# A change to a kernel

A Trainium2 kernel in Tile for eight cores. Each change is traced through the code before it is run; then its result is given, and at the end why.

## The inputs

From the reference program:

~~~python
kernel_name = 'mk_conv_attn_hybrid_d2_conv_nchw256_r2_5ba38e'
~~~

The reference program's inputs, by name, type and shape, before any split over the cores:

~~~text
x: bfloat16 [2, 128, 32, 32]
L0_conv_wq: bfloat16 [128, 128]
L0_conv_bq: bfloat16 [128]
L0_conv_wk: bfloat16 [128, 128]
L0_conv_bk: bfloat16 [128]
L0_conv_wv: bfloat16 [128, 128]
L0_conv_bv: bfloat16 [128]
L0_conv_gamma: bfloat16 [128]
L0_conv_beta: bfloat16 [128]
L1_attn_Wqkv: bfloat16 [128, 3072]
L1_attn_bqkv: bfloat16 [3072]
L1_attn_W0: bfloat16 [1024, 128]
L1_attn_b0: bfloat16 [128]
L1_ffn_Wr: bfloat16 [128, 8]
L1_ffn_br: bfloat16 [8]
L1_ffn_W1: bfloat16 [8, 128, 256]
L1_ffn_b1: bfloat16 [8, 256]
L1_ffn_W2: bfloat16 [8, 256, 128]
L1_ffn_b2: bfloat16 [8, 128]
L1_ffn_gamma: bfloat16 [128]
L1_ffn_beta: bfloat16 [128]
~~~

## The kernel

This version passes the check below. Parts that the changes do not touch are left out, as marked.

~~~python
from contextlib import ExitStack
import numpy as np
import ml_dtypes
import concourse.bass as bass
from concourse import mybir
F32 = mybir.dt.float32
BF = mybir.dt.bfloat16
F16 = mybir.dt.float16
AX = mybir.AxisListType
ALU = mybir.AluOpType
ACT = mybir.ActivationFunctionType
GROUPS = [list(range(8))]
SCALE = 128 ** -0.5
# ... lines 14 to 27 left out
    return mask.astype(ml_dtypes.bfloat16)
def spans(base, third):
    r0 = -(-(base - third) // 3)
    r1 = (base + 1023 - third) // 3
    return r0, r1 - r0 + 1, 3 * r0 + third - base
def gather(tc, dst, src):
    with tc.collective(replica_groups=GROUPS, shared_outs=[dst], sems=1) as cc:
        inc = cc.remote_dma_broadcast_einops(dst, src, remote_sem=cc.sems[0], repeat="R p f -> S p R f")
        cc.wait_inc(cc.sems[0], inc, acquire=[dst])
def kernel(tc, ins, outs):
    nc = tc.nc
    ET = mybir.EngineType
    pid = nc.partition_id()
    qb = pid % 4
    img = pid // 4
    t_mask = nc.inline_tensor(conv_mask(), name="t_mask")
    tab_np = np.concatenate(
        [
            np.eye(128, dtype=np.float32),
            np.kron(np.eye(32), np.full((4, 4), 0.25)).astype(np.float32),
            np.eye(128).astype(ml_dtypes.bfloat16).view(np.float32),
            np.eye(128, dtype=np.float16).view(np.float32),
        ],
        axis=1,
    )
    t_tab = nc.inline_tensor(tab_np, name="t_tab")
    cls = np.zeros((3, 384), np.float16)
    cls[(1 + np.arange(384)) % 3, np.arange(384)] = 1
    t_cls = nc.inline_tensor(cls, name="t_cls")
    two = np.kron(np.eye(2), np.ones((1, 256))).astype(ml_dtypes.bfloat16)
    t_two = nc.inline_tensor(two, name="t_two")
# ... lines 59 to 68 stand in the diff
            return pss.tile([128, 2048], dt, name=name, tag="s")
        def small(name, dt=F32):
            return psm.tile([128, 512 if dt is F32 else 1024], dt, name=name, tag="m")
        xt = cst.tile([128, 1024], BF, name="xt")
        xv = ins["x"][0].rearrange("c h w -> c (h w)")
        nc.sync.dma_start(out=xt[:, 0:512], in_=xv[:, 0:512])
        nc.scalar.dma_start(out=xt[:, 512:1024], in_=xv[:, 512:1024])
        wq = cst.tile([128, 128], BF, name="wq")
        wk = cst.tile([128, 128], BF, name="wk")
# ... lines 78 to 96 stand in the diff
        wqkv = cst.tile([128, 3, 128, 8], BF, name="wqkv")
        nc.sync.dma_start(out=wqkv[:].rearrange("c t d h -> c (t d h)"), in_=ins["L1_attn_Wqkv"][:, :])
        bqkv = cst.tile([128, 3, 8], BF, name="bqkv")
        nc.sync.dma_start(out=bqkv[:], in_=ins["L1_attn_bqkv"][:].rearrange("(t d h) -> d t h", t=3, h=8))
        w0 = cst.tile([128, 8, 128], BF, name="w0")
        nc.sync.dma_start(out=w0[:], in_=ins["L1_attn_W0"][:, :].rearrange("(d h) o -> d h o", h=8))
        b0b = cst.tile([128, 128], BF, name="b0b")
        nc.sync.dma_start(out=b0b[:], in_=ins["L1_attn_b0"][:].partition_broadcast(128))
        clsm = cst.tile([3, 384], F16, name="clsm")
        nc.sync.dma_start(out=clsm[:], in_=t_cls[:, :])
        w1 = cst.tile([128, 8, 256], BF, name="w1")
        nc.sync.dma_start(out=w1[:], in_=ins["L1_ffn_W1"][:, :, :].rearrange("e d f -> d e f"))
        w2 = cst.tile([128, 8, 2, 128], BF, name="w2")
# ... lines 110 to 117 stand in the diff
        nc.sync.dma_start(out=b2[:], in_=ins["L1_ffn_b2"][:, :])
        wr = cst.tile([128, 8], BF, name="wr")
        nc.sync.dma_start(out=wr[:], in_=ins["L1_ffn_Wr"][:, :])
        brb = cst.tile([128, 8], BF, name="brb")
        nc.sync.dma_start(out=brb[:], in_=ins["L1_ffn_br"][:].partition_broadcast(128))
# ... lines 123 to 132 stand in the diff
        nc.gpsimd.tensor_copy(xqb[:], xt[:, bass.ds(qb * 256, 256)])
        ltm = cst.tile([128, 3, 2048], F16, name="ltm")
        ones16 = cst.tile([128, 1], F16, name="ones16")
        nc.vector.memset(ones16[:], 1.0)
        nc.gpsimd.memset(ltm[:].rearrange("c t m -> c (t m)").bitcast(F32), 0.0)
        wh = cst.tile([128, 3, 128], BF, name="wh")
        nc.gpsimd.tensor_copy(wh[:].unsqueeze(3), wqkv[:, :, :, bass.ds(pid, 1)])
        bh = cst.tile([128, 3], BF, name="bh")
        nc.gpsimd.tensor_copy(bh[:].unsqueeze(2), bqkv[:, :, bass.ds(pid, 1)])
        w0h = cst.tile([128, 128], BF, name="w0h")
# ... lines 143 to 150 stand in the diff
        wv16 = cst.tile([128, 3, 128], F16, name="wv16")
        bw16 = cst.tile([3, 128], F16, name="bw16")
# ... lines 153 to 167 stand in the diff
        mv = cst.tile([128, 2], F32, name="mv")
        nc.vector.bn_aggr(mv[:], st[:].rearrange("p a b -> p (a b)"))
        nc.vector.scalar_tensor_tensor(mv[:, 1:2], mv[:, 0:1], mv[:, 0:1], mv[:, 1:2], ALU.mult, ALU.add)
        gs_ps = small("gs_ps")
        nc.tensor.matmul(gs_ps[:, 0:2], lhsT=grp_t, rhs=mv[:], start=True, stop=True)
        gs = cst.tile([128, 2], F32, name="gs")
        nc.vector.tensor_copy(gs[:], gs_ps[:, 0:2])
        gv = cst.tile([128, 4], F32, name="gv")
        nc.vector.scalar_tensor_tensor(gv[:, 0:1], gs[:, 0:1], gs[:, 0:1], gs[:, 1:2], ALU.mult, ALU.subtract)
        rs = cst.tile([128, 1], F32, name="rs")
        nc.scalar.activation(gv[:, 1:2], gv[:, 0:1], ACT.Ln, bias=eps5[:], scale=-1.0)
        nc.scalar.activation(rs[:], gv[:, 1:2], ACT.Exp, scale=-0.5)
        def masked(t, hf):
            sl = slice(hf * 512, hf * 512 + 512)
            nc.tensor.matmul(s_t[t][:, sl], lhsT=idbf, rhs=mask[:, t, sl], start=True, stop=False)
# ... lines 183 to 228 stand in the diff
            nc.scalar.activation(p16[:, t, :], s_t[t][:], ACT.Exp, bias=sm[:, t, 0:1], accum_out=sm[:, t, 1:2])
        def pdiag(t):
# ... lines 231 to 247 stand in the diff
                    o_ps[t],
                    lhsT=v16[:, kt, :],
                    rhs=pt16[:, t, kt * 128 : kt * 128 + 128],
# ... lines 251 to 280 stand in the diff
        nc.scalar.activation(bq[:, 0:1], bmv[:, 1:2], ACT.Ln, bias=eps5[:])
        nc.scalar.activation(bq[:, 1:2], bq[:, 0:1], ACT.Exp, scale=-0.5)
        nc.vector.tensor_scalar(bq[:, 2:3], bmv[:, 0:1], fc32[:, 0:1], -1.0, ALU.mult, ALU.mult)
# ... lines 284 to 295 stand in the diff
        ls = cst.tile([128, 2, 6], F32, name="ls")
        lmv = cst.tile([128, 2, 2], F32, name="lmv")
        for t in range(2):
            nc.tensor.matmul(xT_ps[t], lhsT=x1[:, t, :], rhs=id32, start=False, stop=True)
        for t in range(2):
            nc.vector.bn_stats(ls[:, t, :], xT_ps[t])
        for t in range(2):
            nc.vector.bn_aggr(lmv[:, t, :], ls[:, t, :])
        lr = cst.tile([128, 2, 2], F32, name="lr")
# ... lines 305 to 357 stand in the diff
        q16 = cst.tile([128, 2, 1024], F16, name="q16")
        k16 = cst.tile([128, 2, 1024], F16, name="k16")
        u16 = cst.tile([128, 4, 4, 128], BF, name="u16")
        md = cst.tile([128, 8, 128], F16, name="md")
        nm = cst.tile([128, 16], F32, name="nm")
        den = cst.tile([128, 16], F32, name="den")
        at = cst.tile([128, 16, 3], F32, name="at")
        dj = cst.tile([128, 128], F16, name="dj")
        pe16 = [cst.tile([128, 1024], F16, name=f"pe16_{i}") for i in range(4)]
        def q_evac(b, t, ps):
            r0, n, n0 = spans(1024 * b, t)
            nc.scalar.activation(q16[:, b, n0 : n0 + 3 * n - 2 : 3], ps[:, 0:n], ACT.Identity, bias=bh32[:, t : t + 1])
        def k_evac(b, t, ps):
# ... lines 371 to 376 stand in the diff
            nc.tensor.matmul(ps[:, 0:n], lhsT=wh[:, t, :], rhs=ltf[:, r0 : r0 + n], start=True, stop=True)
        for t in range(3):
            m0 = (t - 1) % 3
            n = len(range(m0, 2048, 3))
            r0 = 1365 + (1 + m0) // 3
            nc.gpsimd.tensor_copy(ltm[:, t, m0 : m0 + 3 * n - 2 : 3], ltf[:, r0 : r0 + n])
        tiles = [(half, b, b * 8 + 2 * i + half) for half in range(2) for b in range(2) for i in range(4)]
        sc = [None] * 16
        u_ps = [None] * 4
        def score(k):
            _, b, tl = tiles[k]
            lo = (tl - b * 8) * 128
            sc[k] = big(f"sc{k}")
            for hf in range(2):
                sl = slice(hf * 512, hf * 512 + 512)
                nc.tensor.matmul(sc[k][:, sl], lhsT=k16[:, b, lo : lo + 128], rhs=q16[:, b, sl], start=True, stop=True)
        def value(k):
            g, i = k // 4, k % 4
            tl = tiles[k][2]
            if i == 0:
                u_ps[g] = small(f"u_ps{g}")
            dst = u_ps[g][:, i * 128 : i * 128 + 128]
            for t in range(3):
                nc.tensor.matmul(dst, lhsT=ltm[:, t, tl * 128 : tl * 128 + 128], rhs=wv16[:, t, :], start=t == 0, stop=t == 2)
        def vmax2(k):
            nc.vector.tensor_reduce(nm[:, k : k + 1], sc[k][:], axis=AX.X, op=ALU.max, negate=True)
        def exp2(k):
            nc.scalar.activation(pe16[k % 4][:], sc[k][:], ACT.Exp, bias=nm[:, k : k + 1], accum_out=den[:, k : k + 1])
        def own(k):
            _, b, tl = tiles[k]
            lo = (tl - b * 8) * 128
            return pe16[k % 4][:, lo : lo + 128]
        e_ps = [None] * 4
        def pick(k):
            g, i = k // 4, k % 4
            nc.gpsimd.tensor_tensor(md[:, k % 8, :], own(k), id16, ALU.mult)
        def picked(g):
            e_ps[g] = small(f"e_ps{g}")
# ... lines 415 to 425 stand in the diff
            nc.vector.tensor_tensor(at[:, g0 : g0 + 4, 1], e_ps[g][:, 0:4], at[:, g0 : g0 + 4, 0], ALU.mult)
            nc.gpsimd.tensor_tensor(
                send[half][:, b * 4 : b * 4 + 4, :],
                u16[:, g, :, :],
                at[:, g0 : g0 + 4, 1:2].to_broadcast([128, 4, 128]),
                ALU.mult,
            )
        def weigh_last(k):
            nc.vector.reciprocal(at[:, k, 0:1], den[:, k : k + 1])
            nc.vector.scalar_tensor_tensor(dj[:], own(k), 1.0, id16, ALU.mult, ALU.mult, accum_out=at[:, k, 1:2])
        def deliver(k):
            nc.vector.tensor_scalar(
                send[1][:, k - 8, :], u16[:, 3, k - 12, :], at[:, k, 0:1], at[:, k, 1:2], ALU.mult, ALU.mult
            )
        def exchange(half):
            with tc.collective(replica_groups=GROUPS, shared_outs=[recv[half][:]], sems=1) as cc:
                inc = cc.remote_dma_broadcast_einops(
                    recv[half][:], send[half][:], remote_sem=cc.sems[0], rearrange="R p S f -> S p R f"
                )
                cc.wait_inc(cc.sems[0], inc, acquire=[recv[half][:]])
        kk = [big(f"kk{i}") for i in range(3)]
        kp = [kk[i // 2][:, i % 2 * 512 : i % 2 * 512 + 512] for i in range(6)]
        def kproj(i):
            proj(2048 + 1024 * (i // 3), i % 3, kp[i])
        qp = []
        def qproj(i):
            qp.append(small(f"qp{i}"))
            proj(1024 * (i // 3), i % 3, qp[i])
        for i in (0, 1):
            kproj(i)
        qproj(0)
        kproj(2)
# ... lines 458 to 464 stand in the diff
            if i + 2 < 6:
                qproj(i + 2)
            if i == 2:
# ... lines 468 to 481 stand in the diff
            if k in (5, 9, 13):
                picked(k // 4 - 1)
            for j in after.get(k, ()):
# ... lines 485 to 496 stand in the diff
            deliver(k)
        weigh_last(15)
# ... lines 499 to 584 stand in the diff
        for e in range(6):
            expert(e)
            if e == 0:
                nc.vector.tensor_reduce(lg[:], pls[:].rearrange("p (i r) e -> p i e r", i=2), axis=AX.X, op=ALU.add)
                nc.vector.tensor_reduce(rt[:, 0:2], lg[:], axis=AX.X, op=ALU.max)
# ... lines 590 to 629 stand in the diff
            src = w2[:, e, :, :].rearrange("p a b -> p (a b)")
            dst = w2s[:, e, :, :].rearrange("p a b -> p (a b)")
            if e == 2:
                nc.scalar.mul(dst, src, rw[:, 3, e : e + 1])
            elif e == 7:
                nc.gpsimd.tensor_scalar(dst, src, rw[:, 3, e : e + 1], None, ALU.mult)
            else:
                nc.vector.tensor_scalar(dst, src, rw[:, 3, e : e + 1], None, ALU.mult)
        nc.scalar.preload_act_table_set("natural_log_exp_and_others")
        b2j = cst.tile([8, 8], F32, name="b2j")
        b2c = cst.tile([8, 1], F32, name="b2c")
        b2s = cst.tile([8, 128], BF, name="b2s")
        nc.vector.scalar_tensor_tensor(b2j[:], rw[0:8, 3, :], 1.0, tab[0:8, 0:8], ALU.mult, ALU.mult, accum_out=b2c[:])
        nc.vector.tensor_scalar(b2s[:], b2[:], b2c[:], None, ALU.mult)
        lso = cst.tile([128, 2, 6], F32, name="lso")
        lmo = cst.tile([128, 2, 2], F32, name="lmo")
# ... lines 646 to 677 stand in the diff
            )
~~~

## The check

Each version is built for the chip and then run in the instruction-level simulator with its race detector on. The run must end, and the outputs must be finite and agree with the reference within bounds. A version can fail by a data race, a semaphore race, a deadlock, NaN or inf, wrong values, a read of memory that it has not written, or a refusal by the build. The simulator fills memory that was never written with NaN and refuses most reads of bytes that still belong to an earlier tile. Tile gives a tile its slot at its first write; tiles of one tag take their slots in the order in which the code first writes them, while other ready work may be reordered; a deadlock over slots is found when the kernel is built.

## Change 1, to the kernel above

~~~diff
--- before.py
+++ after.py
@@ -59,10 +59,11 @@
     with (
         tc.sbuf_pool(name="cst", bufs=1) as cst,
         tc.manual_schedule(engines={ET.PE, ET.DVE, ET.Activation, ET.Pool}),
+        ExitStack() as rest,
         ExitStack() as banks,
     ):
+        psm = rest.enter_context(tc.psum_pool(name="psm", bufs=2))
         pss = banks.enter_context(tc.psum_pool(name="pss", bufs=3))
-        psm = banks.enter_context(tc.psum_pool(name="psm", bufs=2))
         def big(name):
             return pss.tile([128, 1024], F32, name=name, tag="s")
         def bigh(name, dt):
@@ -78,19 +79,19 @@
         wv = cst.tile([128, 128], BF, name="wv")
         nc.scalar.dma_start(out=wq[:], in_=ins["L0_conv_wq"][:, :])
         nc.scalar.dma_start(out=wk[:], in_=ins["L0_conv_wk"][:, :])
-        nc.scalar.preload_act_table_set("natural_log_exp_and_others")
         tab = cst.tile([128, 384], F32, name="tab")
         nc.sync.dma_start(out=tab[:], in_=t_tab[:, :])
         id32 = tab[:, 0:128]
         grp_t = tab[:, 128:256]
         idbf = tab[:, 256:320].bitcast(BF)
         id16 = tab[:, 320:384].bitcast(F16)
+        nc.scalar.dma_start(out=wv[:], in_=ins["L0_conv_wv"][:, :])
+        nc.scalar.preload_act_table_set("natural_log_exp_and_others")
         mask = cst.tile([128, 2, 1024], BF, name="mask")
         nc.sync.dma_start(
             out=mask[:].rearrange("p t k -> p (t k)"),
             in_=t_mask[bass.ds(qb, 1), :, :].rearrange("o p f -> (o p) f"),
         )
-        nc.sync.dma_start(out=wv[:], in_=ins["L0_conv_wv"][:, :])
         colv = cst.tile([128, 3], BF, name="colv")
         for i, nme in enumerate(("L0_conv_bq", "L0_conv_gamma", "L0_conv_beta")):
             nc.gpsimd.dma_start(out=colv[:, i : i + 1], in_=ins[nme][:].rearrange("(c o) -> c o", o=1))
@@ -110,8 +111,6 @@
         nc.sync.dma_start(out=w2[:], in_=ins["L1_ffn_W2"][:, :, :].rearrange("e (k f) d -> f e k d", k=2))
         b1r = cst.tile([2, 8, 128], BF, name="b1r")
         nc.sync.dma_start(out=b1r[:], in_=ins["L1_ffn_b1"][:, :].rearrange("e (k f) -> k e f", k=2))
-        b1cb = cst.tile([128, 3, 2], BF, name="b1cb")
-        nc.sync.dma_start(out=b1cb[:], in_=ins["L1_ffn_b1"][5:8, :].rearrange("e (k f) -> f e k", k=2))
         twot = cst.tile([2, 512], BF, name="twot")
         nc.sync.dma_start(out=twot[:], in_=t_two[:, :])
         b2 = cst.tile([8, 128], BF, name="b2")
@@ -123,10 +122,16 @@
         fcol = cst.tile([128, 2], BF, name="fcol")
         nc.sync.dma_start(out=fcol[:, 0:1], in_=ins["L1_ffn_gamma"][:].rearrange("(c o) -> c o", o=1))
         nc.sync.dma_start(out=fcol[:, 1:2], in_=ins["L1_ffn_beta"][:].rearrange("(c o) -> c o", o=1))
+        zw = cst.tile([128, 512], BF, name="zw")
+        nc.vector.memset(zw[:], 0.0)
         eps5 = cst.tile([128, 1], F32, name="eps5")
         nc.vector.memset(eps5[:], 1e-5)
         ones32 = cst.tile([128, 1], F32, name="ones32")
         nc.vector.memset(ones32[:], 1.0)
+        cap = cst.tile([128, 8], F32, name="cap")
+        nc.vector.memset(cap[:], 320.0 / 1024.0)
+        one8 = cst.tile([128, 8], F32, name="one8")
+        nc.vector.memset(one8[:], 1.0)
         ones8 = cst.tile([8, 128], BF, name="ones8")
         nc.vector.memset(ones8[:], 1.0)
         xqb = cst.tile([128, 256], BF, name="xqb")
@@ -143,8 +148,8 @@
         nc.gpsimd.tensor_copy(w0h[:].unsqueeze(1), w0[:, bass.ds(pid, 1), :])
         bh32 = cst.tile([128, 3], F32, name="bh32")
         nc.gpsimd.tensor_copy(bh32[:], bh[:])
-        b1c = cst.tile([128, 3, 2], F32, name="b1c")
-        nc.gpsimd.tensor_copy(b1c[:], b1cb[:])
+        bhs = cst.tile([128, 3], F32, name="bhs")
+        nc.gpsimd.tensor_scalar(bhs[:], bh[:], SCALE, None, ALU.mult)
         x1b = cst.tile([128, 2, 128], F32, name="x1b")
         mine = cst.tile([128, 256], F16, name="mine")
         lt = cst.tile([128, 8, 256], F16, name="lt")
@@ -153,15 +158,13 @@
         s_t = [big("s0"), big("s1")]
         def warm(n, dst):
             for _ in range(n):
-                nc.tensor.matmul(dst, lhsT=xt[:, 0:128], rhs=xt[:, 0:512], start=True, stop=True)
+                nc.tensor.matmul(dst, lhsT=zw[:, 0:128], rhs=zw[:], start=True, stop=True)
         def fill(n, dst):
             for _ in range(n):
-                nc.tensor.matmul(dst, lhsT=idbf, rhs=idbf, start=True, stop=True)
-        warm(3, s_t[1][:, 0:512])
+                nc.tensor.matmul(dst, lhsT=zw[:, 0:128], rhs=zw[:, 0:128], start=True, stop=True)
+        warm(8, s_t[1][:, 0:512])
         gt_ps = small("gt_ps")
         nc.tensor.matmul(gt_ps[:, 0:128], lhsT=wq[:], rhs=wk[:], start=True, stop=True)
-        gt32 = cst.tile([128, 128], F32, name="gt32")
-        nc.scalar.copy(gt32[:], gt_ps[:, 0:128])
         st = cst.tile([128, 2, 6], F32, name="st")
         nc.vector.bn_stats(st[:, 0, :], xt[:, 0:512])
         nc.vector.bn_stats(st[:, 1, :], xt[:, 512:1024])
@@ -183,46 +186,53 @@
         bg_ps = small("bg_ps")
         nc.tensor.matmul(bg_ps[:, 0:1], lhsT=wk[:], rhs=colv[:, 0:1], start=True, stop=True)
         bg = cst.tile([128, 2], F32, name="bg")
+        xqn = cst.tile([128, 256], F32, name="xqn")
+        nc.vector.tensor_scalar(xqn[:], xqb[:], gs[:, 0:1], None, ALU.subtract)
         nc.vector.tensor_copy(bg[:, 0:1], bg_ps[:, 0:1])
+        gt32 = cst.tile([128, 128], F32, name="gt32")
+        nc.scalar.mul(gt32[:], gt_ps[:, 0:128], rs[:])
+        nc.vector.tensor_tensor(bg[:, 1:2], bg[:, 0:1], rs[:], ALU.mult)
         warm(2, s_t[1][:, 0:512])
         masked(0, 0)
+        g_ps = [small(f"g_ps{t}")[:, 0:128] for t in range(2)]
+        for t in range(2):
+            nc.tensor.matmul(g_ps[t], lhsT=gt32[:], rhs=xqn[:, t * 128 : t * 128 + 128], start=True, stop=True)
         masked(0, 1)
-        xqn = cst.tile([128, 256], F32, name="xqn")
-        nc.vector.tensor_scalar(xqn[:], xqb[:], gs[:, 0:1], rs[:], ALU.subtract, ALU.mult)
-        g_ps = small("g_ps")
-        nc.tensor.matmul(g_ps[:, 0:256], lhsT=gt32[:], rhs=xqn[:], start=True, stop=True)
-        nc.vector.tensor_tensor(bg[:, 1:2], bg[:, 0:1], rs[:], ALU.mult)
         masked(1, 0)
         masked(1, 1)
-        g_hi = cst.tile([128, 256], F16, name="g_hi")
-        g_lo = cst.tile([128, 256], F16, name="g_lo")
-        gd = cst.tile([128, 256], F32, name="gd")
-        nc.vector.tensor_scalar(g_hi[:], g_ps[:, 0:256], bg[:, 0:1], rs[:], ALU.add, ALU.mult)
-        nc.vector.tensor_scalar(gd[:], g_hi[:], bg[:, 1:2], None, ALU.subtract)
-        nc.vector.scalar_tensor_tensor(g_lo[:], g_ps[:, 0:256], rs[:], gd[:], ALU.mult, ALU.subtract)
-        for g in (g_hi, g_lo):
-            for t in range(2):
-                for hf in range(2):
-                    sl = slice(hf * 512, hf * 512 + 512)
-                    nc.tensor.matmul(
-                        s_t[t][:, sl], lhsT=g[:, t * 128 : t * 128 + 128], rhs=xt[:, sl], start=False, stop=g is g_lo
-                    )
-        wvt_ps = small("wvt_ps", BF)
+        g_hi = cst.tile([128, 2, 128], F16, name="g_hi")
+        g_lo = cst.tile([128, 2, 128], F16, name="g_lo")
+        gd = cst.tile([128, 2, 128], F32, name="gd")
+        nc.vector.tensor_scalar(g_hi[:, 0, :], g_ps[0], bg[:, 0:1], rs[:], ALU.add, ALU.mult)
+        nc.scalar.activation(g_hi[:, 1, :], g_ps[1], ACT.Identity, bias=bg[:, 1:2], scale=rs[:])
+        for t in range(2):
+            nc.vector.tensor_scalar(gd[:, t, :], g_hi[:, t, :], bg[:, 1:2], None, ALU.subtract)
+            nc.vector.scalar_tensor_tensor(g_lo[:, t, :], g_ps[t], rs[:], gd[:, t, :], ALU.mult, ALU.subtract)
+        wvt_ps = bigh("wvt_ps", BF)
         nc.tensor.transpose(wvt_ps[:, 0:128], wv[:], idbf)
         wvr = cst.tile([128, 128], F16, name="wvr")
         nc.scalar.mul(wvr[:], wvt_ps[:, 0:128], rs[:])
+        v16 = cst.tile([128, 8, 128], F16, name="v16")
         v_ps = big("v_ps")
+        def logits(g, t):
+            for hf in range(2):
+                sl = slice(hf * 512, hf * 512 + 512)
+                nc.tensor.matmul(s_t[t][:, sl], lhsT=g[:, t, :], rhs=xt[:, sl], start=False, stop=g is g_lo)
+        logits(g_hi, 0)
+        logits(g_hi, 1)
+        logits(g_lo, 0)
         for kt in range(8):
             nc.tensor.matmul(
                 v_ps[:, kt * 128 : kt * 128 + 128], lhsT=xt[:, kt * 128 : kt * 128 + 128], rhs=wvr[:], start=True, stop=True
             )
-        v16 = cst.tile([128, 8, 128], F16, name="v16")
+        logits(g_lo, 1)
+        nc.scalar.copy(v16[:].rearrange("p a b -> p (a b)"), v_ps[:])
         p16 = cst.tile([128, 2, 1024], F16, name="p16")
         pt16 = cst.tile([128, 2, 1024], F16, name="pt16")
         sm = cst.tile([128, 2, 4], F32, name="sm")
         dg = cst.tile([128, 2, 128], F16, name="dg")
         o_ps = [small(f"o_ps{t}")[:, 0:128] for t in range(2)]
-        pt_ps = [[None, None], [None, None]]
+        pt_ps = [None, None]
         def vmax(t):
             nc.vector.tensor_reduce(sm[:, t, 0:1], s_t[t][:], axis=AX.X, op=ALU.max, negate=True)
         def pexp(t):
@@ -231,17 +241,18 @@
             nc.vector.reciprocal(sm[:, t, 2:3], sm[:, t, 1:2])
             nc.vector.tensor_scalar(dg[:, t, :], id16, sm[:, t, 2:3], None, ALU.mult)
         def ptr(t):
-            for h in range(2):
-                pt_ps[t][h] = big(f"pt_ps{t}{h}")
-                for i in range(4):
-                    kt = h * 4 + i
-                    nc.tensor.matmul(
-                        pt_ps[t][h][:, i * 128 : i * 128 + 128],
-                        lhsT=p16[:, t, kt * 128 : kt * 128 + 128],
-                        rhs=dg[:, t, :],
-                        start=True,
-                        stop=True,
-                    )
+            pt_ps[t] = big(f"pt_ps{t}")
+            for kt in range(8):
+                nc.tensor.matmul(
+                    pt_ps[t][:, kt * 128 : kt * 128 + 128],
+                    lhsT=p16[:, t, kt * 128 : kt * 128 + 128],
+                    rhs=dg[:, t, :],
+                    start=True,
+                    stop=True,
+                )
+        def pt_evac(t):
+            nc.vector.tensor_copy(pt16[:, t, 0:512], pt_ps[t][:, 0:512])
+            nc.scalar.copy(pt16[:, t, 512:1024], pt_ps[t][:, 512:1024])
         def pv(t):
             for kt in range(8):
                 nc.tensor.matmul(
@@ -251,30 +262,60 @@
                     start=kt == 0,
                     stop=kt == 7,
                 )
-        v16f = v16[:].rearrange("p a b -> p (a b)")
         vmax(0)
         vmax(1)
+        whT_ps = bigh("whT_ps", BF)
+        for t in range(3):
+            nc.tensor.transpose(whT_ps[:, t * 128 : t * 128 + 128], wh[:, t, :], idbf)
+        whT = cst.tile([128, 3, 128], BF, name="whT")
+        nc.scalar.copy(whT[:].rearrange("p a b -> p (a b)"), whT_ps[:, 0:384])
         pexp(0)
         pexp(1)
+        wv_ps = big("wv_ps")
+        for t in range(3):
+            nc.tensor.matmul(wv_ps[:, t * 128 : t * 128 + 128], lhsT=whT[:, t, :], rhs=w0h[:], start=True, stop=True)
+        nc.tensor.matmul(wv_ps[0:3, 384:512], lhsT=bh[:], rhs=w0h[:], start=True, stop=True)
         pdiag(0)
-        nc.vector.tensor_copy(v16f[:, 0:512], v_ps[:, 0:512])
-        nc.scalar.copy(v16f[:, 512:1024], v_ps[:, 512:1024])
         ptr(0)
         pdiag(1)
-        nc.vector.tensor_copy(pt16[:, 0, 0:512], pt_ps[0][0][:, 0:512])
-        nc.scalar.copy(pt16[:, 0, 512:1024], pt_ps[0][1][:, 0:512])
+        pt_evac(0)
         ptr(1)
-        nc.vector.tensor_copy(pt16[:, 1, 0:512], pt_ps[1][0][:, 0:512])
-        nc.scalar.copy(pt16[:, 1, 512:1024], pt_ps[1][1][:, 0:512])
+        pt_evac(1)
         pv(0)
         st6 = cst.tile([128, 2, 6], F32, name="st6")
         nc.vector.bn_stats(st6[:, 0, :], o_ps[0])
         pv(1)
         nc.vector.bn_stats(st6[:, 1, :], o_ps[1])
+        nc.scalar.copy(bw16[:], wv_ps[0:3, 384:512])
+        nc.scalar.copy(wv16[:].rearrange("p a b -> p (a b)"), wv_ps[:, 0:384])
         st96 = cst.tile([128, 8, 12], F32, name="st96")
         gather(tc, st96[:], st6[:].rearrange("p a b -> p (a b)"))
+        ones128 = cst.tile([128, 128], F32, name="ones128")
+        nc.vector.memset(ones128[:], 1.0 / 128)
+        wr32 = cst.tile([128, 8], F32, name="wr32")
+        nc.vector.tensor_copy(wr32[:], wr[:])
+        gb32 = cst.tile([128, 2], F32, name="gb32")
+        nc.vector.tensor_copy(gb32[:], fcol[:])
+        br4 = cst.tile([128, 8], F32, name="br4")
+        nc.vector.tensor_scalar(br4[:], brb[:], 0.25, None, ALU.mult)
         fc32 = cst.tile([128, 4], F32, name="fc32")
         nc.vector.tensor_copy(fc32[:, 0:2], colv[:, 1:3])
+        x1 = cst.tile([128, 2, 128], F32, name="x1")
+        xT_ps = [big(f"xT_ps{t}")[:, 0:128] for t in range(2)]
+        for t in range(2):
+            nc.tensor.matmul(xT_ps[t], lhsT=xqb[:, t * 128 : t * 128 + 128], rhs=idbf, start=True, stop=False)
+        bias_ps = big("bias_ps")
+        for i in range(3):
+            nc.tensor.matmul(
+                bias_ps[:, -i % 3 * 128 : -i % 3 * 128 + 128], lhsT=clsm[:, i * 128 : i * 128 + 128], rhs=bw16[:], start=True, stop=True
+            )
+        wm_ps = bias_ps
+        nc.tensor.matmul(wm_ps[:, 512:520], lhsT=ones128[:], rhs=wr32[:], start=True, stop=True)
+        bias_t = cst.tile([128, 6, 128], F16, name="bias_t")
+        nc.scalar.copy(bias_t[:, 0:3, :].rearrange("p a b -> p (a b)"), bias_ps[:, 0:384])
+        nc.gpsimd.tensor_copy(bias_t[:, 3:6, :], bias_t[:, 0:3, :])
+        idle = big("idle")
+        fill(10, idle[:, 0:128])
         bmv = cst.tile([128, 2], F32, name="bmv")
         nc.vector.bn_aggr(bmv[:], st96[:].rearrange("p a b -> p (a b)"))
         bq = cst.tile([128, 3], F32, name="bq")
@@ -284,12 +325,6 @@
         ab = cst.tile([128, 2], F32, name="ab")
         nc.vector.scalar_tensor_tensor(ab[:, 1:2], bq[:, 2:3], bq[:, 1:2], fc32[:, 1:2], ALU.mult, ALU.add)
         nc.vector.tensor_scalar(ab[:, 0:1], bq[:, 1:2], fc32[:, 0:1], None, ALU.mult)
-        x1 = cst.tile([128, 2, 128], F32, name="x1")
-        xT_ps = [big(f"xT_ps{t}")[:, 0:128] for t in range(2)]
-        for t in range(2):
-            nc.tensor.matmul(xT_ps[t], lhsT=xqb[:, t * 128 : t * 128 + 128], rhs=idbf, start=True, stop=False)
-        idle = big("idle")
-        fill(16, idle[:, 0:128])
         nc.scalar.activation(x1[:, 0, :], o_ps[0], ACT.Relu, bias=ab[:, 1:2], scale=ab[:, 0:1])
         nc.vector.tensor_scalar(x1[:, 1, :], o_ps[1], ab[:, 0:1], ab[:, 1:2], ALU.mult, ALU.add)
         nc.vector.tensor_scalar(x1[:, 1, :], x1[:, 1, :], 0.0, None, ALU.max)
@@ -305,53 +340,24 @@
         nc.scalar.activation(lr[:, 0, :], lmv[:, :, 1], ACT.Ln, bias=eps5[:])
         nc.scalar.activation(lr[:, 1, :], lr[:, 0, :], ACT.Exp, scale=-0.5)
         fill(12, idle[:, 0:128])
-        nb = cst.tile([128, 1], F32, name="nb")
         lt16 = cst.tile([128, 2, 128], F16, name="lt16")
-        nc.vector.tensor_scalar(nb[:], lmv[:, 1, 0:1], lr[:, 1, 1:2], -1.0, ALU.mult, ALU.mult)
-        nc.vector.tensor_scalar(lt16[:, 0, :], xT_ps[0], lmv[:, 0, 0:1], lr[:, 1, 0:1], ALU.subtract, ALU.mult)
-        nc.scalar.activation(lt16[:, 1, :], xT_ps[1], ACT.Identity, bias=nb[:], scale=lr[:, 1, 1:2])
-        ltT_ps = [small(f"ltT_ps{t}", F16)[:, 0:128] for t in range(2)]
-        for t in range(2):
-            nc.tensor.transpose(ltT_ps[t], lt16[:, t, :], id16)
+        dl = cst.tile([128, 2, 128], F16, name="dl")
+        for t in range(2):
+            nc.vector.tensor_scalar(lt16[:, t, :], xT_ps[t], lmv[:, t, 0:1], None, ALU.subtract)
+        for t in range(2):
+            nc.scalar.mul(dl[:, t, :], id16, lr[:, 1, t : t + 1])
+        ltT_ps = [small(f"ltT_ps{t}")[:, 0:128] for t in range(2)]
+        for t in range(2):
+            nc.tensor.matmul(ltT_ps[t], lhsT=lt16[:, t, :], rhs=dl[:, t, :], start=True, stop=True)
         nc.vector.tensor_copy(mine[:, 0:128], ltT_ps[0])
         nc.scalar.copy(mine[:, 128:256], ltT_ps[1])
         gather(tc, lt[:], mine[:])
         for t in range(2):
             nc.vector.tensor_tensor(x1b[:, t, :], xT_ps[t], b0b[:], ALU.add)
-        whT_ps = bigh("whT_ps", BF)
-        for t in range(3):
-            nc.tensor.transpose(whT_ps[:, t * 128 : t * 128 + 128], wh[:, t, :], idbf)
-        whT = cst.tile([128, 3, 128], BF, name="whT")
-        nc.scalar.copy(whT[:].rearrange("p a b -> p (a b)"), whT_ps[:, 0:384])
-        warm(2, idle[:, 0:512])
-        wv_ps = big("wv_ps")
-        for t in range(3):
-            nc.tensor.matmul(wv_ps[:, t * 128 : t * 128 + 128], lhsT=whT[:, t, :], rhs=w0h[:], start=True, stop=True)
-        nc.tensor.matmul(wv_ps[0:3, 384:512], lhsT=bh[:], rhs=w0h[:], start=True, stop=True)
-        nc.scalar.copy(bw16[:], wv_ps[0:3, 384:512])
-        nc.scalar.copy(wv16[:].rearrange("p a b -> p (a b)"), wv_ps[:, 0:384])
-        warm(2, idle[:, 0:512])
-        ones128 = cst.tile([128, 128], F32, name="ones128")
-        nc.vector.memset(ones128[:], 1.0 / 128)
-        wr32 = cst.tile([128, 8], F32, name="wr32")
-        nc.vector.tensor_copy(wr32[:], wr[:])
-        wm_ps = big("wm_ps")
-        nc.tensor.matmul(wm_ps[:, 0:8], lhsT=ones128[:], rhs=wr32[:], start=True, stop=True)
         wrm = cst.tile([128, 8], F32, name="wrm")
-        nc.vector.tensor_tensor(wrm[:], wr32[:], wm_ps[:, 0:8], ALU.subtract)
+        nc.vector.tensor_tensor(wrm[:], wr32[:], wm_ps[:, 512:520], ALU.subtract)
         nc.vector.tensor_scalar(wrm[:], wrm[:], 1.0 / 1024, None, ALU.mult)
-        bias_ps = big("bias_ps")
-        for i in range(3):
-            nc.tensor.matmul(
-                bias_ps[:, -i % 3 * 128 : -i % 3 * 128 + 128], lhsT=clsm[:, i * 128 : i * 128 + 128], rhs=bw16[:], start=True, stop=True
-            )
-        bias_t = cst.tile([128, 6, 128], F16, name="bias_t")
-        nc.scalar.copy(bias_t[:, 0:3, :].rearrange("p a b -> p (a b)"), bias_ps[:, 0:384])
-        nc.gpsimd.tensor_copy(bias_t[:, 3:6, :], bias_t[:, 0:3, :])
-        gb32 = cst.tile([128, 2], F32, name="gb32")
-        nc.vector.tensor_copy(gb32[:], fcol[:])
-        br4 = cst.tile([128, 8], F32, name="br4")
-        nc.vector.tensor_scalar(br4[:], brb[:], 0.25, None, ALU.mult)
+        warm(5, idle[:, 0:512])
         ltf = lt[:].rearrange("c r f -> c (r f)")
         send = [cst.tile([128, 8, 128], BF, name=f"send{i}") for i in range(2)]
         recv = [cst.tile([128, 8, 128], BF, name=f"recv{i}") for i in range(2)]
@@ -371,6 +377,11 @@
             r0, n, n0 = spans(2048 + 1024 * b, t)
             nc.vector.tensor_scalar(
                 k16[:, b, n0 : n0 + 3 * n - 2 : 3], ps[:, 0:n], bh32[:, t : t + 1], SCALE, ALU.add, ALU.mult
+            )
+        def ka_evac(b, t, ps):
+            r0, n, n0 = spans(2048 + 1024 * b, t)
+            nc.scalar.activation(
+                k16[:, b, n0 : n0 + 3 * n - 2 : 3], ps[:, 0:n], ACT.Identity, bias=bhs[:, t : t + 1], scale=SCALE
             )
         def proj(base, t, ps):
             r0, n, n0 = spans(base, t)
@@ -415,11 +426,14 @@
             for i in range(4):
                 nc.tensor.matmul(e_ps[g][:, i : i + 1], lhsT=md[:, (4 * g + i) % 8, :], rhs=ones16[:], start=True, stop=True)
         def u_evac(g):
+            c0 = -tiles[4 * g][2] % 3
+            if g == 3:
+                nc.vector.tensor_tensor(
+                    u16[:, g, :, :], u_ps[g][:].rearrange("p (a b) -> p a b", a=4), bias_t[:, c0 : c0 + 4, :], ALU.add
+                )
+                return
             nc.scalar.copy(u16[:, g, :, :].rearrange("p a b -> p (a b)"), u_ps[g][:])
-            c0 = tiles[4 * g][2]
-            nc.gpsimd.tensor_tensor(
-                u16[:, g, :, :], u16[:, g, :, :], bias_t[:, -c0 % 3 : -c0 % 3 + 4, :], ALU.add
-            )
+            nc.gpsimd.tensor_tensor(u16[:, g, :, :], u16[:, g, :, :], bias_t[:, c0 : c0 + 4, :], ALU.add)
         def weigh(g):
             half, b, g0 = g // 2, g % 2, g * 4
             nc.vector.reciprocal(at[:, g0 : g0 + 4, 0], den[:, g0 : g0 + 4])
@@ -458,7 +472,7 @@
         qproj(1)
         for i in (3, 4, 5):
             kproj(i)
-        for i in range(4):
+        for i in (0, 1, 2, 3, 5):
             k_evac(i // 3, i % 3, kp[i])
         for i in range(6):
             q_evac(i // 3, i % 3, qp[i])
@@ -468,14 +482,11 @@
                 score(0)
             if i == 3:
                 score(1)
-        vmax2(0)
-        for i in (4, 5):
-            k_evac(1, i % 3, kp[i])
+        ka_evac(1, 1, kp[4])
         score(2)
         after = {2: (0, 1), 3: (2, 3), 5: (4, 5), 6: (6, 7), 8: (8, 9), 9: (10, 11), 11: (12, 13), 12: (14, 15)}
         for k in range(16):
-            if k > 0:
-                vmax2(k)
+            vmax2(k)
             exp2(k)
             if k < 12:
                 pick(k)
@@ -485,12 +496,14 @@
                 value(j)
             if k + 3 < 16:
                 score(k + 3)
-            if k in (4, 7, 10, 13):
-                u_evac(k // 3 - 1)
+            if k in (4, 7, 10, 15):
+                u_evac({4: 0, 7: 1, 10: 2, 15: 3}[k])
             if k in (6, 10, 14):
                 weigh(k // 4 - 1)
             if k == 10:
                 exchange(0)
+        t2s = [small(f"t2s{t}") for t in range(2)]
+        t2_ps = [t2s[t][:, 0:128] for t in range(2)]
         for k in range(12, 15):
             weigh_last(k)
         for k in range(12, 15):
@@ -499,86 +512,75 @@
         deliver(15)
         exchange(1)
         banks.close()
-        t2 = cst.tile([128, 2, 128], F32, name="t2")
-        xx = cst.tile([128, 2, 128], F32, name="xx")
+        t2T = cst.tile([128, 256], F32, name="t2T")
+        t2Tb = cst.tile([128, 256], F32, name="t2Tb")
+        yc = cst.tile([128, 2, 128], F16, name="yc")
+        dr = cst.tile([128, 2, 128], F16, name="dr")
+        rb = cst.tile([128, 2, 128], F32, name="rb")
+        pc = cst.tile([128, 2, 8], F32, name="pc")
         ls3 = cst.tile([128, 2, 6], F32, name="ls3")
         lm3 = cst.tile([128, 2, 2], F32, name="lm3")
-        t2b = cst.tile([128, 2, 128], BF, name="t2b")
-        lr3b = cst.tile([128, 2], BF, name="lr3b")
         ln3 = cst.tile([128, 2], F32, name="ln3")
-        lr3 = cst.tile([128, 2], F32, name="lr3")
         xxT = cst.tile([128, 256], F16, name="xxT")
-        t2T = cst.tile([128, 256], F32, name="t2T")
-        cs = cst.tile([128, 128], F32, name="cs")
         dmy = cst.tile([1, 1], F32, name="dmy")
         p3 = banks.enter_context(tc.psum_pool(name="p3", bufs=1, reuse_waits="tile"))
         def bank(name, tag, bufs):
             return p3.tile([128, 512], F32, name=name, tag=tag, bufs=bufs)
         h_ps = [None] * 8
         def bias1(e):
-            h_ps[e] = bank(f"h_ps{e}", "h", 5)
+            h_ps[e] = bank(f"h_ps{e}", "h", 4)
             nc.tensor.matmul(h_ps[e][:], lhsT=b1r[:, e, :], rhs=twot[:], start=True, stop=False)
-        t2_ps = [bank(f"t2_ps{t}", "t", 2)[:, 0:128] for t in range(2)]
+        t2T_ps = bank("t2T_ps", "y", 1)
         xxT_ps = bank("xxT_ps", "x", 1)
         def resid(t):
+            sl = slice(t * 128, t * 128 + 128)
             for r in range(8):
                 nc.tensor.matmul(t2_ps[t], lhsT=idbf, rhs=recv[t][:, r, :], start=False, stop=r == 7)
+            for r in range(8):
+                nc.tensor.matmul(t2T_ps[:, sl], lhsT=recv[t][:, r, :], rhs=idbf, start=False, stop=r == 7)
             nc.vector.bn_stats(ls3[:, t, :], t2_ps[t])
-            nc.scalar.copy(t2[:, t, :], t2_ps[t])
             nc.vector.bn_aggr(lm3[:, t, :], ls3[:, t, :])
-            nc.vector.tensor_copy(t2b[:, t, :], t2_ps[t])
+            nc.scalar.copy(t2T[:, sl], t2T_ps[:, sl])
             nc.scalar.activation(ln3[:, t : t + 1], lm3[:, t, 1:2], ACT.Ln, bias=eps5[:])
-            nc.scalar.activation(lr3b[:, t : t + 1], ln3[:, t : t + 1], ACT.Exp, scale=-0.5)
-            nc.scalar.activation(lr3[:, t : t + 1], ln3[:, t : t + 1], ACT.Exp, scale=-0.5)
-            if t == 0:
-                nc.vector.tensor_scalar(xx[:, 0, :], t2[:, 0, :], lm3[:, 0, 0:1], lr3[:, 0:1], ALU.subtract, ALU.mult)
+            nc.vector.tensor_scalar(yc[:, t, :], t2_ps[t], lm3[:, t, 0:1], None, ALU.subtract)
+            nc.scalar.activation(rb[:, t, :], ln3[:, t : t + 1].to_broadcast([128, 128]), ACT.Exp, scale=-0.5)
+            nc.scalar.mul(dr[:, t, :], id16, rb[:, t, 0:1])
+            nc.tensor.matmul(t2s[0][:, 128 + 8 * t : 136 + 8 * t], lhsT=t2T[:, sl], rhs=wrm[:], start=True, stop=True)
+            nc.vector.tensor_copy(pc[:, t, :], t2s[0][:, 128 + 8 * t : 136 + 8 * t])
         for t in range(2):
             nc.tensor.matmul(t2_ps[t], lhsT=id32, rhs=x1b[:, t, :], start=True, stop=False)
+            nc.tensor.matmul(t2T_ps[:, t * 128 : t * 128 + 128], lhsT=x1b[:, t, :], rhs=id32, start=True, stop=False)
         resid(0)
-        for e in range(1, 5):
+        nc.tensor.matmul(xxT_ps[:, 0:128], lhsT=yc[:, 0, :], rhs=dr[:, 0, :], start=True, stop=True)
+        nc.vector.tensor_copy(xxT[:, 0:128], xxT_ps[:, 0:128])
+        for e in range(2):
             bias1(e)
-        h_ps[0] = bank("h_ps0", "h", 5)
-        warm(6, h_ps[0][:])
         resid(1)
         nc.scalar.activation(dmy[:], ones32[0:1, :], ACT.Gelu)
-        nc.tensor.transpose(xxT_ps[:, 0:128], xx[:, 0, :], id32)
-        fill(6, h_ps[0][:, 0:128])
-        cl_ps = bank("cl_ps", "t", 2)
-        for t in range(2):
-            nc.tensor.matmul(cl_ps[:, 0:1], lhsT=t2b[:, t, :], rhs=lr3b[:, t : t + 1], start=t == 0, stop=t == 1)
-        nc.vector.tensor_copy(cs[:], cl_ps[:, 0:1].to_broadcast([128, 128]))
-        nc.vector.tensor_scalar(xx[:, 1, :], t2[:, 1, :], lm3[:, 1, 0:1], lr3[:, 1:2], ALU.subtract, ALU.mult)
-        fill(4, h_ps[0][:, 0:128])
-        t2T_ps = bank("t2T_ps", "t", 2)
-        for t in range(2):
-            nc.tensor.transpose(t2T_ps[:, t * 128 : t * 128 + 128], t2[:, t, :], id32)
-        nc.tensor.matmul(cl_ps[:, 8:16], lhsT=cs[:], rhs=wrm[:], start=True, stop=True)
-        nc.tensor.transpose(xxT_ps[:, 128:256], xx[:, 1, :], id32)
-        nc.tensor.matmul(h_ps[0][:], lhsT=b1r[:, 0, :], rhs=twot[:], start=True, stop=False)
+        bias1(2)
+        for t in range(2):
+            nc.tensor.matmul(t2s[0][:, 160:168], lhsT=rb[:, t, :], rhs=pc[:, t, :], start=t == 0, stop=t == 1)
         pl = cst.tile([128, 8], F32, name="pl")
-        nc.vector.tensor_tensor(pl[:], cl_ps[:, 8:16], br4[:], ALU.add)
+        nc.vector.tensor_tensor(pl[:], t2s[0][:, 160:168], br4[:], ALU.add)
+        nc.tensor.matmul(xxT_ps[:, 128:256], lhsT=yc[:, 1, :], rhs=dr[:, 1, :], start=True, stop=True)
+        nc.vector.tensor_copy(xxT[:, 128:256], xxT_ps[:, 128:256])
+        bias1(3)
         pls = cst.tile([128, 8, 8], F32, name="pls")
         gather(tc, pls[:], pl[:])
-        nc.vector.tensor_copy(xxT[:], xxT_ps[:, 0:256])
+        nc.gpsimd.tensor_scalar(t2Tb[:], t2T[:], gb32[:, 1:2], None, ALU.add)
         hh = cst.tile([128, 8, 2, 256], BF, name="hh")
         def expert(e):
-            if e >= 5:
-                h_ps[e] = bank(f"h_ps{e}", "h", 5)
+            if e >= 4:
+                bias1(e)
             for k in range(2):
                 nc.tensor.matmul(
                     h_ps[e][:, k * 256 : k * 256 + 256],
                     lhsT=w1[:, e, k * 128 : k * 128 + 128],
                     rhs=xxT[:],
-                    start=e >= 5,
-                    stop=e >= 5 or k == 1,
+                    start=False,
+                    stop=k == 1,
                 )
-            if e < 5:
-                nc.scalar.activation(hh[:, e, :, :].rearrange("p a b -> p (a b)"), h_ps[e][:], ACT.Gelu)
-            else:
-                for k in range(2):
-                    nc.scalar.activation(
-                        hh[:, e, k, :], h_ps[e][:, k * 256 : k * 256 + 256], ACT.Gelu, bias=b1c[:, e - 5, k : k + 1]
-                    )
+            nc.scalar.activation(hh[:, e, :, :].rearrange("p a b -> p (a b)"), h_ps[e][:], ACT.Gelu)
         lg = cst.tile([128, 2, 8], F32, name="lg")
         rt = cst.tile([128, 16], F32, name="rt")
         th = cst.tile([128, 4, 16], F32, name="th")
@@ -590,40 +592,40 @@
                 nc.vector.tensor_tensor(lg[:], lg[:], rt[:, 0:2].unsqueeze(2).to_broadcast([128, 2, 8]), ALU.subtract)
                 nc.scalar.activation(th[:, 0, :], lg[:].rearrange("p a b -> p (a b)"), ACT.Tanh, scale=0.5)
         nc.vector.tensor_scalar(th[:, 1, :], th[:, 0, :], -1.0, 1.0, ALU.mult, ALU.add)
-        nc.vector.reciprocal(th[:, 2, :], th[:, 1, :])
         ex = cst.tile([128, 2, 8], F32, name="ex")
-        nc.vector.tensor_scalar(ex[:].rearrange("p a b -> p (a b)"), th[:, 2, :], 2.0, -1.0, ALU.mult, ALU.add)
+        nc.vector.scalar_tensor_tensor(
+            ex[:].rearrange("p a b -> p (a b)"), th[:, 0, :], 1.0, th[:, 1, :], ALU.add, ALU.divide
+        )
         nc.vector.tensor_reduce(rt[:, 2:4], ex[:], axis=AX.X, op=ALU.add)
-        nc.vector.reciprocal(rt[:, 4:6], rt[:, 2:4])
-        nc.vector.tensor_tensor(ex[:], ex[:], rt[:, 4:6].unsqueeze(2).to_broadcast([128, 2, 8]), ALU.mult)
-        ld = cst.tile([128, 3, 8], F32, name="ld")
+        nc.vector.tensor_tensor(ex[:], ex[:], rt[:, 2:4].unsqueeze(2).to_broadcast([128, 2, 8]), ALU.divide)
+        ld = cst.tile([128, 2, 8], F32, name="ld")
         nc.vector.tensor_tensor(ld[:, 0, :], ex[:, 0, :], ex[:, 1, :], ALU.add)
-        nc.vector.reciprocal(ld[:, 1, :], ld[:, 0, :])
-        nc.vector.tensor_scalar(ld[:, 2, :], ld[:, 1, :], 320.0 / 1024.0, 1.0, ALU.mult, ALU.min)
+        nc.vector.tensor_tensor(ld[:, 1, :], cap[:], ld[:, 0, :], ALU.divide)
         vt = cst.tile([128, 16], F32, name="vt")
         vd = cst.tile([128, 16], F32, name="vd")
-        nc.vector.tensor_tensor(vt[:, 0:8].unsqueeze(1), ex[:, bass.ds(img, 1), :], ld[:, 2:3, :], ALU.mult)
+        nc.vector.scalar_tensor_tensor(
+            vt[:, 0:8].unsqueeze(1), ld[:, 1:2, :], 1.0, ex[:, bass.ds(img, 1), :], ALU.min, ALU.mult
+        )
         nc.vector.max(vt[:, 8:16], vt[:, 0:8])
         nc.vector.tensor_scalar(vd[:], vt[:], vt[:, 8:9], None, ALU.subtract)
-        nc.scalar.activation(th[:, 3, :], vd[:], ACT.Tanh, scale=0.5)
+        nc.scalar.activation(th[:, 3, :], vd[:], ACT.Tanh, scale=-0.5)
         expert(6)
         expert(7)
-        y_ps = [bank(f"y_ps{t}", "h", 5)[:, 0:128] for t in range(2)]
-        for t in range(2):
-            nc.tensor.matmul(y_ps[t], lhsT=id32, rhs=xx[:, t, :], start=True, stop=False)
-        fill(6, bank("idle3", "x", 1)[:, 0:128])
+        y_ps = [bank(f"y_ps{t}", "h", 4)[:, 0:128] for t in range(2)]
+        for t in range(2):
+            nc.tensor.matmul(y_ps[t], lhsT=dr[:, t, :], rhs=yc[:, t, :], start=True, stop=False)
+        fill(24, bank("idle3", "x", 1)[:, 0:128])
         e2 = cst.tile([128, 3, 16], F32, name="e2")
-        nc.vector.tensor_scalar(e2[:, 0, :], th[:, 3, :], -1.0, 1.0, ALU.mult, ALU.add)
+        nc.vector.tensor_scalar(e2[:, 0, :], th[:, 3, :], 1.0, None, ALU.add)
         nc.vector.reciprocal(e2[:, 1, :], e2[:, 0, :])
-        nc.vector.tensor_scalar(e2[:, 2, :], e2[:, 1, :], 2.0, -1.0, ALU.mult, ALU.add)
-        nc.vector.tensor_reduce(rt[:, 7:8], e2[:, 2, 0:8], axis=AX.X, op=ALU.add)
-        nc.vector.reciprocal(rt[:, 8:9], rt[:, 7:8])
+        nc.vector.scalar_tensor_tensor(
+            e2[:, 2, 0:8], e2[:, 1, 0:8], 2.0, one8[:], ALU.mult, ALU.subtract, accum_out=rt[:, 7:8]
+        )
         rw = cst.tile([128, 4, 8], F32, name="rw")
-        nc.vector.tensor_scalar(rw[:, 0, :], e2[:, 2, 0:8], e2[:, 1, 9:10], rt[:, 8:9], ALU.subtract, ALU.mult)
+        nc.vector.tensor_scalar(rw[:, 0, :], e2[:, 2, 0:8], e2[:, 1, 9:10], rt[:, 7:8], ALU.subtract, ALU.divide)
         nc.vector.tensor_scalar(rw[:, 1, :], vt[:, 0:8], vt[:, 9:10], 0.5, ALU.is_ge, ALU.mult)
         nc.scalar.activation(rw[:, 2, :], rw[:, 0, :], ACT.Tanh)
         wd = rw[:, 3, :]
-        nc.scalar.activation(t2T[:], t2T_ps[:, 0:256], ACT.Identity, bias=gb32[:, 1:2])
         nc.vector.scalar_tensor_tensor(wd, rw[:, 2, :], 1.0, rw[:, 1, :], ALU.add, ALU.mult)
         w2s = cst.tile([128, 8, 2, 128], BF, name="w2s")
         for e in range(8):
@@ -646,32 +648,46 @@
         lno = cst.tile([128, 2], F32, name="lno")
         lro = cst.tile([128, 2], F32, name="lro")
         z = cst.tile([128, 2, 128], F16, name="z")
+        dz = cst.tile([128, 2, 128], F16, name="dz")
         fin = cst.tile([128, 256], BF, name="fin")
-        zT_ps = [None, None]
-        def combine(t):
-            for e in range(8):
+        def part(t, es):
+            for e in es:
                 for k in range(2):
                     nc.tensor.matmul(
                         y_ps[t], lhsT=hh[:, e, k, t * 128 : t * 128 + 128], rhs=w2s[:, e, k, :], start=False, stop=False
                     )
+        def close(t):
             nc.tensor.matmul(y_ps[t], lhsT=ones8[:], rhs=b2s[:], start=False, stop=True)
             nc.vector.bn_stats(lso[:, t, :], y_ps[t])
             nc.vector.bn_aggr(lmo[:, t, :], lso[:, t, :])
             nc.scalar.activation(lno[:, t : t + 1], lmo[:, t, 1:2], ACT.Ln, bias=eps5[:])
+            nc.vector.tensor_scalar(z[:, t, :], y_ps[t], lmo[:, t, 0:1], None, ALU.subtract)
             nc.scalar.activation(lro[:, t : t + 1], lno[:, t : t + 1], ACT.Exp, scale=-0.5)
+            nc.scalar.mul(dz[:, t, :], id16, lro[:, t : t + 1])
         def finish(t):
             sl = slice(t * 128, t * 128 + 128)
-            zT_ps[t] = p3.tile([128, 1024], F16, name=f"zT_ps{t}", tag="t", bufs=2)
-            nc.vector.tensor_scalar(z[:, t, :], y_ps[t], lmo[:, t, 0:1], lro[:, t : t + 1], ALU.subtract, ALU.mult)
-            nc.tensor.transpose(zT_ps[t][:, 0:128], z[:, t, :], id16)
-            nc.vector.scalar_tensor_tensor(fin[:, sl], zT_ps[t][:, 0:128], gb32[:, 0:1], t2T[:, sl], ALU.mult, ALU.add)
-        combine(0)
-        combine(1)
+            zT = small(f"zT{t}")[:, 0:128]
+            nc.tensor.matmul(zT, lhsT=z[:, t, :], rhs=dz[:, t, :], start=True, stop=True)
+            nc.vector.scalar_tensor_tensor(fin[:, sl], zT, gb32[:, 0:1], t2Tb[:, sl], ALU.mult, ALU.add)
+        part(0, range(8))
+        close(0)
+        part(1, range(8))
+        finish(0)
+        close(1)
+        finish(1)
         fall = cst.tile([128, 8, 256], BF, name="fall")
-        for t in range(2):
-            finish(t)
-            sl = slice(t * 128, t * 128 + 128)
-            gather(tc, fall[:, :, sl], fin[:, sl])
+        with tc.collective(replica_groups=GROUPS, shared_outs=[fall[:]], sems=2) as cc:
+            incs = [
+                cc.remote_dma_broadcast_einops(
+                    fall[:, :, t * 128 : t * 128 + 128],
+                    fin[:, t * 128 : t * 128 + 128],
+                    remote_sem=cc.sems[t],
+                    repeat="R p f -> S p R f",
+                )
+                for t in range(2)
+            ]
+            for t in range(2):
+                cc.wait_inc(cc.sems[t], incs[t], acquire=[fall[:]])
         for b in range(2):
             nc.sync.dma_start(
                 out=outs[0][b].rearrange("c h w -> c (h w)").rearrange("c (r f) -> c r f", r=4), in_=fall[:, 4 * b : 4 * b + 4, :]
~~~

### Trace

1. The diff, in order.
- `psm` (2 banks) moves to the `rest` stack and is opened before `pss`. `banks.close()` then closes only `pss`.
- The `wv` load moves to the ACT queue. `b1cb`/`b1c` go. `zw`, `cap`, `one8`, `bhs` appear.
- `warm`/`fill` use `zw`. `gt32` takes the `rs` scale, and `xqn` loses it.
- `g_ps` becomes two small tiles, and `g_hi`/`g_lo` become 3-D. `wvt_ps` moves to tag "s".
- `pt_ps` becomes one big tile per t. The `whT_ps`, `wv_ps`, `bias_ps` blocks move ahead of the BN gather or its consumers. `wm_ps` becomes columns 512:520 of `bias_ps`.
- LayerNorm scales go into `dl`, and transposes become matmuls.
- `ka_evac` is added, and `u_evac(3)` moves to k = 15.
- Tail: `t2s` in `psm`; `t2T_ps` (tag "y"), `xxT_ps` ("x") and four "h" banks in `p3`; both `t2_ps` and `t2T_ps` accumulate.
- Router arithmetic uses divide. `combine` becomes `part`/`close`. The last gather uses two semaphores.

2. PSUM space. `psm` has 2 tiles of 512 fp32, so 2 banks. `pss` has 3 tiles of 4 KiB, so 6 banks. That makes 8. After `banks.close()`, `p3` has h 4 + y 1 + x 1 = 6, with `psm` still at 2. Again 8, which is exactly the memory.

3. Is the folded scale still the same number? `gt_ps` = wq.T @ wk has the query channel on partitions, and `matmul(g_ps[t], lhsT=gt32, rhs=xqn)` contracts over that channel. Scaling row c of `gt32` by rs[c] equals scaling row c of `xqn`. For t = 1, `Identity, bias=bg[:, 1:2], scale=rs` gives g·rs + bg·rs, equal to the DVE form (g + bg)·rs. `bg[:, 1:2]` is written earlier in the code. The values agree.

4. Tag "m" at the front: gt, gs, bg, g_ps0, g_ps1, o_ps0, o_ps1. `gt_ps` is now held until `gt32`, which needs `rs`, hence `gs_ps`; that is the second slot. `gs_ps` is freed by the copy to `gs`. Nothing needed by `gt32` waits for `bg_ps`, so there is no cycle.

5. Tag "s", three slots. s1 and s0 are live, and `wvt_ps` is third. `v_ps` takes wvt's slot after `wvr`, which its matmuls need anyway. `whT_ps` takes v_ps's slot after the `v16` copy, which comes before it on ACT. `wv_ps` follows the `whT` copy. `pt_ps[0]` and `pt_ps[1]` follow the two `pexp` reads. `xT_ps` follows the evacuations. All close.

6. Next come `xT_ps0`, `xT_ps1`, `bias_ps`, then `idle = big("idle")` with `fill(10, idle[:, 0:128])`. Both xT tiles are still wanted by `x1b`. `bias_ps` is still wanted by `nc.vector.tensor_tensor(wrm[:], wr32[:], wm_ps[:, 512:520], ALU.subtract)`, written far below. That is four tiles for three slots. If DVE kept strictly to the written order, `wrm` would stand behind `bn_stats(ls, xT_ps)`, which needs a PE matmul behind the fill: a cycle. `wrm` itself needs only `wr32` and the wm matmul, both issued before the fill. Ready work may be reordered, and hoisting `wrm` frees the slot. How far `manual_schedule` forbids that is not printed, so this remains a possible deadlock only.

7. Scores. `k_evac` covers 0, 1, 2, 3, 5, and `ka_evac(1, 1, kp[4])` covers 4. ka gives ps·SCALE + bh·SCALE, matching (ps + bh)·SCALE. `score(2)` reuses kk2 after both of its halves are read. `u_ps3` is first written at k = 11, `e_ps2` at k = 13, and `u_evac(3)` runs at k = 15, before `deliver(12)`. Two "m" slots suffice.

8. The tail's accumulators. What do the written-bits do in `t2T_ps`, a single 2 KiB bank of 512 fp32? The opening loop runs:
`for t in range(2): matmul(t2_ps[t], ..., start=True, stop=False)` and `matmul(t2T_ps[:, t * 128 : t * 128 + 128], lhsT=x1b[:, t, :], rhs=id32, start=True, stop=False)`.
- t = 0: the bank's bits are cleared, columns 0:128 receive x1b[0] transposed, and their bits are set.
- t = 1: `start=True` again in the same bank and the same four quadrants. The Trainium skill's PSUM page states that a first matmul clears the bits of the whole bank over the quadrants it writes and leaves the data alone. Columns 0:128 keep x1b[0]'s data, but their bits are now clear. Columns 128:256 are written and set.

9. Then `resid(0)`. Its first matmul into `t2T_ps[:, 0:128]` is r = 0 with `start=False`. The bits there are clear, so it overwrites: x1b[0] is lost and recv[0][:, 0] stands alone. r = 1 adds, and so on to r = 7. The result is the sum of the eight received blocks without x1 + b0. For t = 1 the bits of columns 128:256 are still set, so `resid(1)` accumulates correctly. No start falls in that bank between them: `xxT_ps`, `h_ps` and `t2s` are other banks.

10. Might order rescue it? Both opening matmuls precede `resid(0)` on PE, and the skill's TensorE page has matmuls start and complete in program order. `resid(0)` also waits for the exchanged `recv[0]`. Nothing rewrites the residual into columns 0:128.

11. Where it goes: `nc.scalar.copy(t2T[:, sl], t2T_ps[:, sl])`, then `t2Tb` = t2T + beta, added in `fin[:, 0:128]`. Half of each core's output lacks the residual. `pc[:, 0, :]` and the router logits are wrong too. All stays finite.

12. `t2_ps` does not share the fault: `t2s[0]` and `t2s[1]` are separate banks. The starts at 128 + 8·t and 160 in `t2s[0]` come after `t2_ps[0]` has its r = 7, and the 160:168 group runs both of its matmuls together.

13. Remaining places. The x banks' `xxT` halves are each a single matmul with start. `h_ps` opens with one whole-bank bias matmul and both k halves then add. In the last gather each half has its own semaphore and both are awaited before the stores. Tanh with scale −0.5 plus 1 equals the former 1 − tanh.

14. Weighing. Step 6 is a build deadlock only if `wrm` cannot move up. On a chip, steps 8 to 11 hold on every schedule, with no error raised, only wrong numbers. The forecast is finite outputs that miss the reference in the first half-tiles, with a slot deadlock as the lesser possibility.

Verdict before the run: it gives wrong values (chance of passing: 7 in 100).

### Result

The version deadlocked.

~~~text
concourse.bass_interp.DeadlockException: Deadlock detected!
Tile idle_365 (needed by I-366, InstMatmult from kernel.py::164) is waiting for a slot of tag 's' of pool 'pss' (bufs=3); all of that tag's slots are held by bias_ps_357, xT_ps0_353, xT_ps1_354.
If the tiles on a line above must be live at the same time, raise bufs= for their tag or give some of them another tag.
Core 0, ins I-367, InstMatmult from kernel.py::164 deadlocked waiting for instruction I-366, InstMatmult from kernel.py::164 to start in instruction I-367
Core 0, ins I-368, InstMatmult from kernel.py::164 deadlocked waiting for instruction I-367, InstMatmult from kernel.py::164 to start in instruction I-368
Core 0, ins I-390, InstMatmult from kernel.py::334 deadlocked waiting for instruction I-375, InstMatmult from kernels/tile_own_e
~~~

## Why change 1 failed

Another version passed the same check. Against the failing version (the hunks that bear on the fault; 4 others are left out):

~~~diff
--- before.py
+++ after.py
@@ -314,6 +312,9 @@
         bias_t = cst.tile([128, 6, 128], F16, name="bias_t")
         nc.scalar.copy(bias_t[:, 0:3, :].rearrange("p a b -> p (a b)"), bias_ps[:, 0:384])
         nc.gpsimd.tensor_copy(bias_t[:, 3:6, :], bias_t[:, 0:3, :])
+        wrm = cst.tile([128, 8], F32, name="wrm")
+        nc.vector.tensor_tensor(wrm[:], wr32[:], wm_ps[:, 512:520], ALU.subtract)
+        nc.vector.tensor_scalar(wrm[:], wrm[:], 1.0 / 1024, None, ALU.mult)
         idle = big("idle")
         fill(10, idle[:, 0:128])
         bmv = cst.tile([128, 2], F32, name="bmv")
@@ -354,9 +355,6 @@
         gather(tc, lt[:], mine[:])
         for t in range(2):
             nc.vector.tensor_tensor(x1b[:, t, :], xT_ps[t], b0b[:], ALU.add)
-        wrm = cst.tile([128, 8], F32, name="wrm")
-        nc.vector.tensor_tensor(wrm[:], wr32[:], wm_ps[:, 512:520], ALU.subtract)
-        nc.vector.tensor_scalar(wrm[:], wrm[:], 1.0 / 1024, None, ALU.mult)
         warm(5, idle[:, 0:512])
         ltf = lt[:].rearrange("c r f -> c (r f)")
         send = [cst.tile([128, 8, 128], BF, name=f"send{i}") for i in range(2)]
@@ -536,6 +534,7 @@
             sl = slice(t * 128, t * 128 + 128)
             for r in range(8):
                 nc.tensor.matmul(t2_ps[t], lhsT=idbf, rhs=recv[t][:, r, :], start=False, stop=r == 7)
+            nc.tensor.matmul(t2T_ps[:, sl], lhsT=x1b[:, t, :], rhs=id32, start=True, stop=False)
             for r in range(8):
                 nc.tensor.matmul(t2T_ps[:, sl], lhsT=recv[t][:, r, :], rhs=idbf, start=False, stop=r == 7)
             nc.vector.bn_stats(ls3[:, t, :], t2_ps[t])
@@ -549,7 +548,6 @@
             nc.vector.tensor_copy(pc[:, t, :], t2s[0][:, 128 + 8 * t : 136 + 8 * t])
         for t in range(2):
             nc.tensor.matmul(t2_ps[t], lhsT=id32, rhs=x1b[:, t, :], start=True, stop=False)
-            nc.tensor.matmul(t2T_ps[:, t * 128 : t * 128 + 128], lhsT=x1b[:, t, :], rhs=id32, start=True, stop=False)
         resid(0)
         nc.tensor.matmul(xxT_ps[:, 0:128], lhsT=yc[:, 0, :], rhs=dr[:, 0, :], start=True, stop=True)
         nc.vector.tensor_copy(xxT[:, 0:128], xxT_ps[:, 0:128])
~~~

The message names the pair: `idle_365` wants a fourth slot of tag 's' (`bufs=3`) while `bias_ps_357`, `xT_ps0_353` and `xT_ps1_354` hold all three.

The change writes `bias_ps` and the first `xT_ps` matmuls before `fill(10, idle[:, 0:128])`, and makes `wm_ps = bias_ps`. The last read of that tile is `nc.vector.tensor_tensor(wrm[:], wr32[:], wm_ps[:, 512:520], ALU.subtract)`, written after the LayerNorm block. `tc.manual_schedule(engines={ET.PE, ET.DVE, ET.Activation, ET.Pool})` is printed; read as keeping those engines in written order, it closes a cycle. PE stands at the fill. On DVE, `wrm` stands behind `nc.vector.bn_stats(ls[:, t, :], xT_ps[t])`, which needs the PE matmul with `rhs=id32`, behind the fill. The two `xT_ps` tiles cannot go either: their `x1b` reads also stand behind that `bn_stats`. The message prints mainly the PE half; the DVE half is borne out by the repair, which moves the `wrm` read above the fill and passes.

The rule is slot counting, from the code and the message. In the earlier kernel `wm_ps` and `bias_ps` were separate tiles first written after `idle`, with `wrm` directly behind its matmul.

The first two hunks printed above move `wrm` to just before `idle`: `bias_ps` is then read out and its slot freed. This cures the cycle.

On a chip. The build stops while the instructions are being ordered, so no program exists and nothing reaches a chip.

The trace in hindsight. Step 6 counted the four tiles and walked the cycle correctly, then dropped it: "Ready work may be reordered, and hoisting `wrm` frees the slot." It assumed DVE could move `wrm` up, and treated the limit as unprinted. The line `tc.manual_schedule(engines={... ET.DVE ...})` stands in the first hunk and lists both PE and DVE. It should have led to walking both engines in written order. Step 14 then ranked this below the wrong values, though a slot deadlock is met at the build, before any value exists.

Steps 8 to 11 hold on a chip by the skill's rule that a starting matmul clears the whole bank's written-bits; not run, since the build stopped first. The passing version lacks that fault: the last two hunks printed above put each `t2T_ps` start inside `resid(t)`, so columns 0:128 are complete before the second start. The other slot counts in steps 4, 5 and 7 are not contradicted by the message.

To carry over. When a tile is reused for a second result or first written earlier under `tc.manual_schedule`, count the live tiles of its tag at the next first write and walk the listed engines in written order to each holder's last read. If the last read of every holder sits behind work that needs the waiting instruction, treat it as a certain deadlock.
